# A change to a kernel

A Trainium2 kernel in raw Bass. Each change is traced through the code before it is run; then its result is given, and at the end why.

## The inputs

The reference program's inputs, by name, type and shape:

~~~text
x: float32 [2, 128, 512]
ctx_1024: float32 [2, 2048, 512]
mask_BxS2_bk0: bool [2, 2048]
L0_xattn_g1: float32 [512]
L0_xattn_b1: float32 [512]
L0_xattn_g2: float32 [512]
L0_xattn_b2: float32 [512]
L0_xattn_Wq: float32 [512, 1024]
L0_xattn_Wkv: float32 [512, 2048]
L0_xattn_Wout: float32 [1024, 512]
L0_attn_qw: float32 [512, 512]
L0_attn_kw: float32 [512, 512]
L0_attn_vw: float32 [512, 512]
L0_attn_ow: float32 [512, 512]
L0_ffn_Wg: float32 [512, 2048]
L0_ffn_bg: float32 [2048]
L0_ffn_Wu: float32 [512, 2048]
L0_ffn_bu: float32 [2048]
L0_ffn_Wd: float32 [2048, 512]
L0_ffn_bd: float32 [512]
L0_ffn_Wq: float32 [512, 512]
L0_ffn_keys: float32 [4, 64, 2, 64]
L0_ffn_down_embed: float32 [2048, 512]
L0_ffn_up_embed: float32 [2048, 512]
~~~

## The kernel

This version passes the check below. Parts that the changes do not touch are left out, as marked.

~~~python
from contextlib import ExitStack
import numpy as np
import concourse.bass as bass
from concourse import mybir
F32 = mybir.dt.float32
F32R = mybir.dt.float32r
U8 = mybir.dt.uint8
U32 = mybir.dt.uint32
ALU = mybir.AluOpType
ACT = mybir.ActivationFunctionType
AX = mybir.AxisListType
P = 128
EPS = 1e-5
HI, LO = 0, 1
def perceiver_layer(nc, x, ctx1024, mask, g1, b1, g2, b2, Wq, Wkv, Wout, qw, kw, vw, ow,
                    Wg, bg, Wu, bu, Wd, bd, fWq, keys, down, up, rope_cos, rope_sin, causal, select, out):
    B, L, D = x.shape
    N = ctx1024.shape[1]
    KD = D // P
    INNER = Wq.shape[1]
    DH = 64
    H = INNER // DH
    CW = 512
    NT = CW // P
    ROUNDS = N // CW
    HG = 4
# ... lines 27 to 29 left out
    XSC = DH ** -0.5
    SH, SD = 16, D // 16
    SSC = SD ** -0.5
    BIG = 1e30
    T2 = B * L
    F = Wg.shape[1]
    NEXP = down.shape[0]
    NK = 64
    RH = 4
    ETS = NEXP // P
    assert (B, L, D, N, F, NEXP) == (2, 128, 512, 2048, 2048, 2048)
    with ExitStack() as stack:
        def sb(name, shape, dt=F32):
            return stack.enter_context(nc.sbuf_tensor(name, shape, dt))
        def sem(name):
            return stack.enter_context(nc.semaphore(name))
        W = sb("W", [P, 16384], F32R)
        with nc.sbuf_tensor("QA", [P, 8192], F32R) as QA:
            pass
        with nc.sbuf_tensor("OTA", [P, 4096], F32R) as OTA:
            pass
        tail = sb("tail", [P, 4096])
        late = sb("late", [P, 4096])
        XA = sb("XA", [P, 8192], F32R)
        KV = sb("KV", [P, 8192], F32R)
        raw = sb("raw", [P, 2048])
        work = sb("work", [P, 2048])
        xst = sb("xst", [P, CW])
        PT = sb("PT", [P, 2, 2, CW], F32R)
        O = sb("O", [P, B, INNER])
        xres = sb("xres", [P, B, D])
# ... lines 61 to 66 stand in the diff
        rstd = sb("rstd", [P, 4])
        half = sb("half", [P, 4])
        mold = sb("mold", [P, B, H])
        mcur = sb("mcur", [P, 2, HG])
        negm = sb("negm", [P, 2, HG])
# ... lines 72 to 75 left out
        small = sb("small", [P, 64])
        pS = stack.enter_context(nc.psum_tensor("pS", [P, 2, 512], F32))
        pJ = stack.enter_context(nc.psum_tensor("pJ", [P, 2, 512], F32))
        pT = stack.enter_context(nc.psum_tensor("pT", [P, 2, 512], F32))
        pV = stack.enter_context(nc.psum_tensor("pV", [P, 512], F32))
        pX = stack.enter_context(nc.psum_tensor("pX", [P, 512], F32))
# ... lines 82 to 87 left out
        SP = work[:, 0:1024].rearrange("p (c n) -> p c n", c=2)
# ... lines 89 to 91 left out
        Of = O[:, :, :].rearrange("p b n -> p (b n)")
        Kg1, Kb1, Kg2, Kb2, Kbg, Kbu = 0, 4, 8, 12, 16, 32
        d_x = sem("d_x"); d_vec = sem("d_vec"); d_wq = sem("d_wq"); d_wkv = [sem("d_wkvA"), sem("d_wkvB")]
        d_raw = sem("d_raw"); d_mask = sem("d_mask")
        s_ident = sem("s_ident"); s_zero = sem("s_zero"); s_vt = sem("s_vt"); s_vec = sem("s_vec")
        s_wqh = sem("s_wqh"); s_wql = sem("s_wql"); s_wkvh = sem("s_wkvh"); s_wkvl = sem("s_wkvl")
        s_q = sem("s_q"); s_qh = sem("s_qh"); s_ql = sem("s_ql")
        s_stat = sem("s_stat"); s_rst = sem("s_rst"); s_lat = sem("s_lat"); s_latn = sem("s_latn"); s_bn = sem("s_bn"); s_ch = sem("s_chain")
        s_norm = sem("s_norm"); s_xtr = sem("s_xtr"); s_xh = sem("s_xh"); s_xT = sem("s_xT")
        s_mb = sem("s_mb")
        s_qk = sem("s_qk"); s_ttr = sem("s_ttr"); s_negm = sem("s_negm"); s_exp = sem("s_exp")
# ... lines 103 to 114 stand in the diff
        s_gu = sem("s_gu"); s_ge = sem("s_ge"); s_gur = sem("s_gur"); s_a = sem("s_a"); s_ah = sem("s_ah"); s_al = sem("s_al"); s_mo = sem("s_mo")
        s_dve2 = sem("s_dve2"); s_tk = sem("s_tk"); s_tke = sem("s_tke"); s_gn = sem("s_gn"); s_pl = sem("s_pl"); s_simc = sem("s_simc"); s_gt = sem("s_gt"); s_gh = sem("s_gh"); s_gl = sem("s_gl")
        s_selr = sem("s_selr"); s_iota = sem("s_iota")
        s_gd = sem("s_gd"); s_gexp = sem("s_gexp"); s_md = sem("s_md"); s_hs = sem("s_hs"); s_hs1 = sem("s_hs1"); s_dt = sem("s_dt"); s_dh = sem("s_dh"); s_dl = sem("s_dl")
        s_w = sem("s_w"); s_we = sem("s_we"); s_wr = sem("s_wr"); s_c = sem("s_c"); s_chi = sem("s_chi"); s_cl = sem("s_cl"); s_eo = sem("s_eo")
        s_ex = sem("s_ex"); s_exe = sem("s_exe"); s_fin = sem("s_fin")
        w4 = lambda w: w.rearrange("(k p) n -> p k n", p=P)
        blocks = [w4(Wout)[:, 0:4, :], w4(Wout)[:, 4:8, :], w4(qw), w4(kw), w4(vw), w4(ow), w4(fWq)]
# ... lines 123 to 128 left out
        FB = 7
        EB = FB + 12
        is_down = lambda n: n >= EB and (n - EB) % 2 == 0
        n_split = lambda n: sum(not is_down(m) for m in range(n))
        stage_of = lambda n: 0 if n < 2 else n if n < 4 else 1 - n % 2
        users = lambda n: [m for m in range(n) if stage_of(m) == stage_of(n)]
        staged = lambda n: (raw[:, :], work[:, :], late[:, 0:2048], late[:, 2048:4096])[stage_of(n)]
        slot_of = lambda n: 5 if n == 0 else (n - 1) % 4 if n < FB else (2, 3, 0, 4, 1)[(n - FB) % 5]
        slot = lambda n, part: (XA[:, 4096:8192] if slot_of(n) == 4 else XA[:, 0:4096] if slot_of(n) == 5 else W[:, 4096 * slot_of(n):4096 * slot_of(n) + 4096])[
# ... lines 138 to 148 left out
        def slot_free(eng, n):
            before = [m for m in range(n) if slot_of(m) == slot_of(n)]
            if before or slot_of(n) == 4:
                wait_used(eng, before[-1] if before else 5)
            elif n > 0:
                eng.wait_ge(s_proj, LAT + STEPS * ROUNDS)
            else:
                eng.wait_ge(s_proj, LAT + STEPS * ROUNDS - STEPS // 2)
        slot4 = lambda n, part: slot(n, part).rearrange("p (k n) -> p k n", k=4)
        def wait_staged(eng, n):
            eng.wait_ge(d_w[stage_of(n)], 16 * (len(users(n)) + 1))
        OT = OTA[:, :].rearrange("p (s c t) -> p s c t", s=2, c=8)
        HT = XA[:, 0:2048].rearrange("p (s c t) -> p s c t", s=2, c=4)
        QTs = XA[:, 2048:4096].rearrange("p (s c t) -> p s c t", s=2, c=4)
        AT = XA[:, 4096:6144].rearrange("p (s c t) -> p s c t", s=2, c=4)
        VV = XA[:, 6144:8192].rearrange("p (s b n) -> p s b n", s=2, b=B)
        KB = KV[:, :].rearrange("p (s c b h t) -> p s c b h t", s=2, c=4, b=B, h=4)
        rope = sb("rope", [P, 2, 16])
        cmask = sb("cmask", [P, P])
        QR = late[:, 0:1024].rearrange("p (b n) -> p b n", b=B)
        KR = late[:, 1024:2048].rearrange("p (b n) -> p b n", b=B)
        RTMP = late[:, 2048:3072].rearrange("p (i h e) -> p i h e", i=4, h=SH)
        SM = late[:, 3072:4096].rearrange("p (c n) -> p c n", c=2)
        hn = Of[:, 0:1024].rearrange("p (b n) -> p b n", b=B)
        an = Of[:, 1024:2048].rearrange("p (b n) -> p b n", b=B)
# ... lines 174 to 186 left out
        CM = late[:, 1536:1792]
        EXC = late[:, 1792:2048]
        EQ = late[:, 2048:4096]
        EW, MW = late[:, 2048:3072], late[:, 3072:4096]
# ... lines 191 to 196 stand in the diff
        WC = tail[:, 3072:3584].rearrange("p (c n) -> p c n", c=2)
        V8, IXF, VALS, EV, N8 = (tail[:, a:b] for a, b in ((3584, 3648), (3648, 3712), (3712, 3744), (3744, 3776), (3776, 3808)))
        ZS, OFF, EXB = tail[:, 3808:3812], tail[:, 3812:3816], tail[:, 3816:3818]
        IOTA, W8, GE = tail[:, 3818:3882], tail[:, 3882:3890], tail[:, 3890:3922]
        IX = sb("IX", [P, 64], U32)
# ... lines 202 to 225 left out
        def kv_copy(i, par, lat, s, op):
            src = pJ[:, i % 2, 0:T2 if lat else CW]
# ... lines 228 to 233 left out
        def _(sp):
# ... lines 235 to 273 left out
            for n in order:
                if n == FB + 2:
                    sp.wait_ge(s_pv2, 8)
                    sp.dma_start(EQ, select).then_inc(d_sel, 16)
                    for side in range(2):
                        sp.dma_start(xst[0:NK, 256 * side:256 * side + 256].rearrange("k (h n) -> k h n", h=RH),
                                     keys.rearrange("h k p n -> p k h n")[side]).then_inc(d_key, 16)
                if n == FB + 4:
                    sp.wait_ge(s_tt, 14)
                    sp.dma_start(hn[:, 0, :], bd.partition_broadcast(P)).then_inc(d_bd, 16)
                if n == 0:
                    sp.wait_ge(s_xtr, 4 * 2 * ROUNDS + 4)
                if n == 2:
# ... lines 287 to 298 stand in the diff
            sp.wait_ge(d_out, 16)
        @block.gpsimd
        def _(pool):
            gp = nc.gpsimd
            gp.memset(ident[:, :], 0.0).then_inc(s_ident, 1)
            gp.memset(half[:, :], -0.5).then_inc(s_zero, 1)
            gp.memset(QA[:, :].bitcast(U32), 0).then_inc(s_zero, 1)
# ... lines 306 to 315 left out
            def split_lo(n):
                pool.wait_ge(s_whi, n_split(n) + 1)
                gp.tensor_tensor(slot(n, LO), staged(n), slot(n, HI).bitcast(F32), ALU.subtract).then_inc(s_wlo, 1)
# ... lines 319 to 333 left out
            def unit(it, u, first):
# ... lines 335 to 347 left out
                else:
                    pool.wait_ge(s_alpha, U - UNITS + 1)
                    gp.tensor_tensor(lsum[:, b, hs], lsum[:, b, hs], alpha[:, par, :], ALU.mult).then_inc(s_lt, 1)
                    ov = O[:, b, 256 * g:256 * g + 256].rearrange("p (h e) -> p h e", h=HG)
# ... lines 352 to 354 left out
            def round_(it, first, last):
                for u in range(UNITS):
# ... lines 357 to 364 left out
                    unit(it, u, first)
                    if last and u == G:
                        split_lo(0)
            round_(0, True, False)
# ... lines 369 to 385 stand in the diff
            gp.iota(W8, [[-1, 8]], base=8, channel_multiplier=0, allow_small_or_imprecise_dtypes=True)
            gp.memset(delta[:, :], 0.0).then_inc(s_iota, 1)
            pool.wait_ge(s_iota, 1)
            gp.memset(delta[:, P - 1:P], 1.0).then_inc(s_iota, 1)
            split_lo(FB + 2)
            for ft in range(16):
# ... lines 392 to 399 stand in the diff
                if e >= 2:
                    pool.wait_ge(s_c, e - 1)
                gp.tensor_tensor(HS[:, e % 2, :], MW[:, 0:256], MW[:, 256:512], ALU.add).then_inc(s_hs, 1)
        @block.scalar
        def _(act):
# ... lines 405 to 410 stand in the diff
            def wkv_hi(k):
                act.wait_ge(d_wkv[k % 2], 16 * (k // 2 + 1))
                ac.activation(WKV[:, HI, k, :], (raw[:, :], Of)[k % 2], ACT.Copy).then_inc(s_wkvh, 1)
            def x_evac(e, k, c, n, kg, kb):
# ... lines 415 to 420 left out
            def split_hi(n, quarter=None):
                if not quarter:
                    wait_staged(act, n)
                    slot_free(act, n)
                cs = slice(0, 2048) if quarter is None else slice(512 * quarter, 512 * quarter + 512)
                ins = ac.activation(slot(n, HI)[:, cs], staged(n)[:, cs], ACT.Copy)
                if quarter in (None, 3):
                    ins.then_inc(s_whi, 1)
# ... lines 429 to 447 left out
            def round_(it, first, last):
# ... lines 449 to 460 left out
                for t in range(STEPS):
# ... lines 462 to 467 left out
                    ac.activation(SP[:, t % 2, 0:w], SP[:, t % 2, 0:w], ACT.Exp, bias=negm[:, par, i:i + 1],
                                  scale=XSC, accum_out=rs[:, par, i:i + 1]).then_inc(s_exp, 1)
# ... lines 470 to 485 left out
            round_(0, True, False)
            with act.Fori(1, ROUNDS) as it:
                round_(it, False, False)
            round_(ROUNDS, False, True)
# ... lines 490 to 560 stand in the diff
                if ft < 10 and j == 1:
                    act.wait_ge(s_tk, 3 * (ft // 5) + 1)
                    ac.activation(EV, EV, ACT.Exp).then_inc(s_tke, 1)
                if ft < 10 and j == 2:
                    act.wait_ge(s_tk, 3 * (ft // 5) + 2)
                    ac.activation(ZS, ZS, ACT.Ln).then_inc(s_tke, 1)
# ... lines 567 to 574 left out
            def front(e):
# ... lines 576 to 579 left out
                ac.activation(slot(n, HI)[:, 512 * (e % 4):512 * (e % 4) + 512], pS[:, 0, :], ACT.Copy).then_inc(s_dh, 1)
                act.wait_ge(s_gd, e + 1)
                if e >= 1:
                    act.wait_ge(s_md, e)
                ac.activation(EW, pJ[:, :, :].rearrange("p a n -> p (a n)"), ACT.Exp).then_inc(s_gexp, 1)
            front(0)
# ... lines 586 to 593 stand in the diff
                ac.activation(WE, pS[:, 1, 0:T2], ACT.Tanh, scale=0.5).then_inc(s_we, 1)
                act.wait_ge(s_c, e + 1)
                if e >= 2:
                    act.wait_ge(s_eo, e - 1)
                ac.activation(GT[:, e % 2, HI, :], WC[:, e % 2, :], ACT.Copy).then_inc(s_chi, 1)
        @block.vector
        def _(dve):
            ve = nc.vector
            links = [0]
            def link(ins):
                links[0] += 1
                ins.then_inc(s_ch, 1)
                dve.wait_ge(s_ch, links[0])
            def low(dst, src, hi):
                return ve.tensor_tensor(dst, src, hi.bitcast(F32), ALU.subtract)
# ... lines 609 to 624 left out
            for j in range(2):
                dve.wait_ge(s_wqh, j + 1)
                src = (raw[:, :].rearrange("p (k n) -> p k n", k=2), O[:, :, :])[j]
# ... lines 628 to 645 left out
            def round_(it, first, last):
# ... lines 647 to 662 left out
                for t in range(STEPS):
# ... lines 664 to 709 left out
                    if prep and t % 16 == 6:
                        dve.wait_ge(d_mask, 16 * r + 16)
                        passed(dve)
                        ve.tensor_scalar(MB[:, 1 - c, :], mraw[:, :], BIG, -BIG, ALU.mult, ALU.add).then_inc(s_mb, 1)
                pt_lo(STEPS - 1)
                add_output(UNITS - 1)
            round_(0, True, False)
            with dve.Fori(1, ROUNDS) as it:
# ... lines 718 to 819 stand in the diff
            for b in range(B):
                dve.wait_ge(s_sim, b + 1)
                ve.tensor_copy(SIM[:, b, :], pJ[:, b, :]).then_inc(s_simc, 1)
            dve.wait_ge(s_simc, 2)
            dve.wait_ge(d_bd, 16)
# ... lines 825 to 834 left out
            def top_sides(b):
                for s in range(2):
                    for h in range(RH):
                        col = 256 * s + NK * h
                        last = ve.max(V8v[:, s, h, :], SIM[:, b, col:col + NK])
                link(last)
                for s in range(2):
                    for h in range(RH):
                        col = 256 * s + NK * h
# ... lines 844 to 879 left out
            def place_y(b):
# ... lines 881 to 883 left out
                ve.tensor_scalar(RN[:, :, NK:P], RN[:, :, NK:P], -8.0, None, ALU.add).then_inc(s_gn, 1)
                ve.tensor_scalar(GE, IXFv[:, 0, :], float(NEXP // NK), None, ALU.is_ge)
                dve.wait_ge(s_tke, 3 * b + 3)
                link(ve.tensor_tensor(EXC, EXC, CM, ALU.mult))
                e8 = EXC.rearrange("p (n k) -> p n k", k=8)
                link(ve.tensor_tensor(e8, e8, GE.unsqueeze(2).broadcast_to([P, 32, 8]), ALU.mult))
                link(ve.tensor_reduce(EXB[:, b:b + 1], EXC, AX.X, ALU.add))
# ... lines 891 to 898 stand in the diff
                    (top_sides, top_sums, softmax_sum, place_x, place_y)[ft % 5](ft // 5)
                if ft in (6, 11):
                    b = ft // 11
                    dve.wait_ge(s_gh, b + 1)
                    low(GX[:, LO, :, b, :], pJ[:, b, :].rearrange("p (h t) -> p h t", h=RH), GX[:, HI, :, b, :]).then_inc(s_gl, 1)
# ... lines 904 to 909 left out
            def front(e):
                n = EB + 2 * (e // 4)
                cs = slice(512 * (e % 4), 512 * (e % 4) + 512)
# ... lines 913 to 920 left out
            for e in range(ETS):
# ... lines 922 to 924 left out
                link(ve.scalar_tensor_tensor(out=WR_, in0=WE, scalar=1.0, in1=pS[:, 1, 0:T2], op0=ALU.add, op1=ALU.mult))
                dve.wait_ge(s_hs, e + 1)
                if e == ETS - 1:
                    link(ve.tensor_tensor(HS[:, e % 2, :], HS[:, e % 2, :], EXT, ALU.add))
                ve.scalar_tensor_tensor(out=WC[:, e % 2, :], in0=WR_, scalar=0.5, in1=HS[:, e % 2, :],
# ... lines 930 to 935 stand in the diff
            last.then_inc(s_fin, 1)
        @block.tensor
        def _(pe):
            te = nc.tensor
            def product(dst, a, b, start, stop):
                te.matmul(dst, a(HI), b(HI), start=start, stop=False)
                te.matmul(dst, a(HI), b(LO), start=False, stop=False)
                return te.matmul(dst, a(LO), b(HI), start=False, stop=stop)
# ... lines 944 to 1043 left out
            round_(0, True, False)
            with pe.Fori(1, ROUNDS) as it:
                round_(it, False, False)
            round_(ROUNDS, False, True)
# ... lines 1048 to 1103 stand in the diff
                    last = product((pV, pX)[b][:, col:col + SD], lambda s: PT[:, n % 2, s, P * h:P * h + P],
                                   lambda s: VV[:, s, b, col:col + SD], True, True)
                last.then_inc(s_pv2, 1)
            pe.wait_ge(s_vl, 2)
            scores(0)
# ... lines 1109 to 1127 stand in the diff
                    last = product(pS[:, m // 2, T2 * (m % 2):T2 * (m % 2) + T2],
                                   lambda s: slot4(6, s)[:, k, P * m:P * m + P], lambda s: HT[:, s, k, :], k == 0, k == 3)
                if m % 2:
                    last.then_inc(s_q2, 1)
# ... lines 1132 to 1157 left out
            for ft in range(16):
# ... lines 1159 to 1172 left out
                if ft == 11:
                    pe.wait_ge(s_gl, 2)
                    pe.wait_ge(s_simc, 2)
                    for b in range(B):
                        last = te.transpose(pJ[0:1, 0, P * b:P * b + P], EXB[:, b:b + 1], ident[:, :])
                    last.then_inc(s_ex, 1)
                if ft == 12:
                    pe.wait_ge(s_exe, 1)
                    te.matmul(pJ[:, 1, 0:T2], delta[:, :], exrow[:, :], start=True, stop=True).then_inc(s_ex, 1)
# ... lines 1182 to 1193 stand in the diff
                    pe.wait_ge(s_md, e)
                for i in range(2):
                    te.matmul(pJ[:, i, :], SEL[:, e, :], GX[:, HI, 2 * i:2 * i + 2, :, :], start=True, stop=False)
                    te.matmul(pJ[:, i, :], SEL[:, e, :], GX[:, LO, 2 * i:2 * i + 2, :, :], start=False, stop=True)
                    last = te.matmul(pT[:, i, :], SEL[:, e, :], RT[:, 2 * i:2 * i + 2, :, :], start=True, stop=True)
                last.then_inc(s_gd, 1)
            def reach(e):
# ... lines 1201 to 1205 left out
                for k in range(4):
                    cs = slice(512 * j + P * k, 512 * j + P * k + P)
# ... lines 1208 to 1254 left out
~~~

## The check

Each version is built for the chip and then run in the instruction-level simulator with its race detector on. The run must end, and the outputs must be finite and agree with the reference within bounds. A version can fail by a data race, a semaphore race, a deadlock, NaN or inf, wrong values, a read of memory that it has not written, or a refusal by the build. The simulator fills memory that was never written with NaN and refuses most reads of bytes that still belong to an earlier tile.

## Change 1, to the kernel above

~~~diff
--- before.py
+++ after.py
@@ -61,6 +61,7 @@
         ident = sb("ident", [P, P])
         vrow = sb("vrow", [48, P])
         vec = sb("vec", [P, 48])
+        hbg = sb("hbg", [P, 16])
         mraw = sb("mraw", [P, CW], U8)
         st = sb("st", [P, 4, 6])
         mv = sb("mv", [P, 4, 2])
@@ -103,12 +104,12 @@
         s_proj = sem("s_proj"); s_kvh = sem("s_kvh"); s_kvl = sem("s_kvl")
         s_tr = sem("s_tr"); s_pth = sem("s_pth"); s_ptl = sem("s_ptl"); s_pv = sem("s_pv")
         s_dmt = sem("s_dmt"); s_dm = sem("s_dm"); s_alpha = sem("s_alpha"); s_lt = sem("s_lt"); s_osc = sem("s_osc"); s_ohalf = sem("s_ohalf"); s_oadd = sem("s_oadd")
-        d_w = [sem(f"d_w{i}") for i in range(4)]; d_key = sem("d_key"); d_rope = sem("d_rope"); d_sel = sem("d_sel"); d_out = sem("d_out"); d_bd = sem("d_bd")
+        d_w = [sem(f"d_w{i}") for i in range(4)]; d_key = sem("d_key"); d_rope = sem("d_rope"); d_sel = sem("d_sel"); d_out = sem("d_out"); d_bd = sem("d_bd"); d_down = [sem("d_down0"), sem("d_down1")]; s_eh = sem("s_eh"); s_el = sem("s_el")
         s_whi = sem("s_whi"); s_wlo = sem("s_wlo"); s_wuse = sem("s_wuse")
         s_src = sem("s_src")
         s_tt = sem("s_tt"); s_th = sem("s_th"); s_tl = sem("s_tl")
         s_dve = sem("s_dve"); s_ln = sem("s_ln"); s_pn = sem("s_pn")
-        s_yread = sem("s_yread")
+        s_y = sem("s_y"); s_qkv = sem("s_qkv"); s_mx = sem("s_mx")
         s_vh = sem("s_vh"); s_vl = sem("s_vl"); s_rope = sem("s_rope"); s_kz = sem("s_kz")
         s_sc = sem("s_sc"); s_sm = sem("s_sm"); s_se = sem("s_se"); s_pt2 = sem("s_pt2"); s_p2h = sem("s_p2h"); s_p2l = sem("s_p2l"); s_pv2 = sem("s_pv2")
         s_kt = sem("s_kt"); s_kh = sem("s_kh"); s_kl = sem("s_kl"); s_q2 = sem("s_q2"); s_q2h = sem("s_q2h"); s_q2l = sem("s_q2l"); s_sim = sem("s_sim")
@@ -191,6 +192,7 @@
         GN = tail[:, 0:512].rearrange("p (h n) -> p h n", h=RH)
         RN = tail[:, 512:1024].rearrange("p (h n) -> p h n", h=RH)
         ME = tail[:, 1024:1536].rearrange("p (c n) -> p c n", c=2)
+        MG, MS = tail[:, 2048:2560].rearrange("p (c n) -> p c n", c=2), tail[:, 2816:3072]
         MA = tail[:, 1536:2048].rearrange("p (c n) -> p c n", c=2)
         HS = tail[:, 2048:2560].rearrange("p (c n) -> p c n", c=2)
         WE, WR_ = tail[:, 2560:2816], tail[:, 2816:3072]
@@ -287,12 +289,20 @@
                     sp.wait_ge(s_qk, STEPS * (ROUNDS + 1))
                 if n == 4:
                     sp.wait_ge(s_tr, STEPS * (ROUNDS + 1))
-                if users(n):
-                    m = users(n)[-1]
-                    if is_down(m):
-                        sp.wait_ge(s_dt, 4 * ((m - EB) // 2 + 1))
-                    else:
-                        sp.wait_ge(s_wlo, n_split(m) + 1)
+                if is_down(n):
+                    q = (n - EB) // 2
+                    for j in range(2):
+                        if q == 0 and j == 0:
+                            sp.wait_ge(s_wlo, n_split(users(n)[-1]) + 1)
+                        elif q > 0:
+                            sp.wait_ge(s_dt, 4 * q - 2 + 2 * j)
+                        sp.dma_start(raw[:, 1024 * j:1024 * j + 1024].rearrange("p (k n) -> p k n", k=2),
+                                     blocks[n][:, 2 * j:2 * j + 2, :]).then_inc(d_down[j], 16)
+                    continue
+                if n > EB + 3:
+                    sp.wait_ge(s_el, n - EB - 3)
+                elif users(n):
+                    sp.wait_ge(s_wlo, n_split(users(n)[-1]) + 1)
                 sp.dma_start(staged(n).rearrange("p (k n) -> p k n", k=4), blocks[n]).then_inc(d_w[stage_of(n)], 16)
             sp.wait_ge(s_fin, 1)
             sp.dma_start(out.rearrange("b p d -> p b d"), an).then_inc(d_out, 16)
@@ -369,17 +379,19 @@
             with pool.Fori(1, ROUNDS) as it:
                 round_(it, False, False)
             round_(ROUNDS, False, True)
-            def row_rstd(i):
-                pool.wait_ge(s_ln, i + 1)
-                gp.tensor_scalar(rstd[:, 0:2], mv[:, 0:2, 1], EPS, None, ALU.add).then_inc(s_rst, 1)
-                pool.wait_ge(s_rst, 2 + 2 * ROUNDS + i + 1)
-                gp.tensor_tensor(rstd[:, 0:2], rstd[:, 0:2], half[:, 0:2], ALU.pow).then_inc(s_pn, 1)
+            def row_rstd(i, b):
+                pool.wait_ge(s_ln, 2 * i + b + 1)
+                gp.tensor_scalar(rstd[:, b:b + 1], mv[:, b:b + 1, 1], EPS, None, ALU.add).then_inc(s_rst, 1)
+                pool.wait_ge(s_rst, 2 + 2 * ROUNDS + 2 * i + b + 1)
+                gp.tensor_tensor(rstd[:, b:b + 1], rstd[:, b:b + 1], half[:, b:b + 1], ALU.pow).then_inc(s_pn, 1)
             for n in range(1, 4):
                 split_lo(n)
-            row_rstd(0)
+            for b in range(B):
+                row_rstd(0, b)
             for n in range(4, FB + 2):
                 split_lo(n)
-            row_rstd(1)
+            for b in range(B):
+                row_rstd(1, b)
             pool.wait_ge(s_pv2, 8)
             gp.memset(KV[:, 0:1024].bitcast(U32), 0).then_inc(s_kz, 1)
             gp.iota(IOTA, [[1, NK]], base=0, channel_multiplier=0, allow_small_or_imprecise_dtypes=True)
@@ -392,8 +404,6 @@
                 for n in tile_splits(ft):
                     split_lo(n)
             for e in range(ETS):
-                if e % 4 == 2 and e < ETS - 4:
-                    split_lo(EB + 2 * (e // 4) + 3)
                 pool.wait_ge(s_md, e + 1)
                 gp.tensor_tensor(MW[:, 0:512], MW[:, 0:512], MW[:, 512:1024], ALU.add).then_inc(s_hs1, 1)
                 pool.wait_ge(s_hs1, e + 1)
@@ -405,6 +415,8 @@
             ac = nc.scalar
             act.wait_ge(s_vt, 1)
             ac.activation(vec[:, :], pX[:, 0:48], ACT.Copy).then_inc(s_vec, 1)
+            act.wait_ge(s_vec, 1)
+            ac.mul(hbg[:, :], vec[:, Kbg:Kbg + 16], 0.5)
             act.wait_ge(d_wq, 32)
             ac.activation(WQ[:, HI, 0:2, :], raw[:, :].rearrange("p (k n) -> p k n", k=2), ACT.Copy).then_inc(s_wqh, 1)
             ac.activation(WQ[:, HI, 2:4, :], O[:, :, :], ACT.Copy).then_inc(s_wqh, 1)
@@ -490,71 +502,89 @@
             split_hi(1, 3)
             split_hi(2)
             nb = [0]
-            def transposed_hi(dst, n_banks):
-                for cc in range(n_banks):
-                    act.wait_ge(s_tt, nb[0] + 1)
-                    ac.activation(dst[:, HI, 2 * cc:2 * cc + 2, :], pT[:, nb[0] % 2, :].rearrange("p (c t) -> p c t", c=2),
-                                  ACT.Copy).then_inc(s_th, 1)
-                    nb[0] += 1
-            transposed_hi(OT, 4)
+            def transposed_hi(dst, b, c0=0):
+                act.wait_ge(s_tt, nb[0] + 1)
+                ac.activation(dst[:, HI, c0:c0 + 4, L * b:L * b + L], pT[:, nb[0] % 2, :].rearrange("p (c t) -> p c t", c=4),
+                              ACT.Copy).then_inc(s_th, 1)
+                nb[0] += 1
+            for b in range(B):
+                transposed_hi(OT, b)
+                transposed_hi(OT, b, 4)
             split_hi(3)
-            transposed_hi(HT, 2)
             split_hi(4)
-            split_hi(5)
-            split_hi(6)
-            act.wait_ge(s_wuse, 5)
-            for b in range(B):
+            def values_hi(b):
+                if b == 0:
+                    act.wait_ge(s_qkv, 3)
+                else:
+                    act.wait_ge(s_wuse, 5)
                 ac.activation(VV[:, HI, b, :], (pV, pX)[b][:, :], ACT.Copy).then_inc(s_vh, 1)
-            transposed_hi(QTs, 2)
-            split_hi(7)
-            act.wait_ge(s_kz, 1)
-            for cc in range(2):
+            def keys_hi(b):
                 act.wait_ge(s_tt, nb[0] + 1)
+                if b == 0:
+                    act.wait_ge(s_kz, 1)
                 for h in range(4):
                     rows = slice(SD * h, SD * h + SD)
-                    last = ac.activation(KB[rows, HI, 2 * cc:2 * cc + 2, :, h, :],
-                                         pT[rows, nb[0] % 2, :].rearrange("p (c b t) -> p c b t", c=2, b=B), ACT.Copy)
+                    last = ac.activation(KB[rows, HI, :, b, h, :], pT[rows, nb[0] % 2, :].rearrange("p (c t) -> p c t", c=4), ACT.Copy)
                 last.then_inc(s_th, 1)
                 nb[0] += 1
+            transposed_hi(HT, 0)
+            transposed_hi(HT, 1)
+            split_hi(5)
+            values_hi(0)
+            transposed_hi(QTs, 0)
+            keys_hi(0)
+            values_hi(1)
+            transposed_hi(QTs, 1)
+            keys_hi(1)
+            split_hi(6)
             def p_hi(n):
                 act.wait_ge(s_pt2, n + 1)
                 if n >= 2:
                     act.wait_ge(s_pv2, n - 1)
                 ac.activation(PT[:, n % 2, HI, :], pJ[:, n % 2, :], ACT.Copy).then_inc(s_p2h, 1)
             for n in range(8):
-                act.wait_ge(s_sm, n + 1)
-                ac.activation(SM[:, n % 2, :], SM[:, n % 2, :], ACT.Exp, scale=SSC).then_inc(s_se, 1)
+                act.wait_ge(s_mx, n + 1)
+                for i in range(4):
+                    last = ac.activation(SM[:, n % 2, P * i:P * i + P], SM[:, n % 2, P * i:P * i + P], ACT.Exp,
+                                         bias=negm[:, n % 2, i:i + 1], scale=SSC, accum_out=small[:, 4 * n + i:4 * n + i + 1])
+                last.then_inc(s_se, 1)
                 if n >= 1:
                     p_hi(n - 1)
                 if n == 3:
+                    split_hi(7)
+                if n == 5:
                     split_hi(8)
+                if n == 6:
+                    transposed_hi(AT, 0)
             p_hi(7)
-            transposed_hi(AT, 2)
-            transposed_hi(HT, 2)
+            transposed_hi(AT, 1)
+            transposed_hi(HT, 0)
             act.wait_ge(s_kt, 1)
             act.wait_ge(s_kz, 2)
-            kz = pV[:, 0:256].rearrange("p (m n) -> p m n", m=4)
+            kz = pJ[:, 1, 0:256].rearrange("p (m n) -> p m n", m=4)
             ac.activation(KBk[0:NK, HI, :, 0:NK], kz[0:NK], ACT.Copy)
             ac.activation(KBk[NK:P, HI, :, NK:P], kz[NK:P], ACT.Copy).then_inc(s_kh, 1)
+            transposed_hi(HT, 1)
             for j in range(2):
                 act.wait_ge(s_q2, j + 1)
                 ac.activation(QT2[:, HI, 2 * j:2 * j + 2, :], pS[:, j, :].rearrange("p (m t) -> p m t", m=2), ACT.Copy).then_inc(s_q2h, 1)
             act.wait_ge(d_sel, 16)
             ac.activation(KV[:, 1024:3072], EQ, ACT.Copy).then_inc(s_selr, 1)
             split_hi(FB + 2)
-            def gate_silu(ft):
+            def gate_tanh(ft):
                 act.wait_ge(s_gu, ft + 1)
                 if ft >= 2:
                     act.wait_ge(s_a, ft - 1)
-                ac.activation(ME[:, ft % 2, :], pS[:, ft % 2, 0:T2], ACT.Silu, bias=vec[:, Kbg + ft:Kbg + ft + 1]).then_inc(s_ge, 1)
-            gate_silu(0)
+                ac.activation(MG[:, ft % 2, :], pS[:, ft % 2, 0:T2], ACT.Identity, bias=hbg[:, ft:ft + 1], scale=0.5)
+                ac.activation(ME[:, ft % 2, :], pS[:, ft % 2, 0:T2], ACT.Tanh, bias=hbg[:, ft:ft + 1], scale=0.5).then_inc(s_ge, 1)
+            gate_tanh(0)
             for ft in range(16):
                 act.wait_ge(s_a, ft + 1)
                 if ft >= 2:
                     act.wait_ge(s_mo, ft - 1)
                 ac.activation(ACTT[:, ft % 2, HI, :], MA[:, ft % 2, :], ACT.Copy).then_inc(s_ah, 1)
                 if ft < 15:
-                    gate_silu(ft + 1)
+                    gate_tanh(ft + 1)
                 for n in tile_splits(ft):
                     split_hi(n)
                 j = ft % 5
@@ -586,8 +616,13 @@
             for e in range(ETS):
                 if e + 1 < ETS:
                     front(e + 1)
-                if e % 4 == 2 and e < ETS - 4:
-                    split_hi(EB + 2 * (e // 4) + 3)
+                if e % 4 >= 2 and e < ETS - 4:
+                    n, j = EB + 2 * (e // 4) + 3, e % 4 - 2
+                    if j == 0:
+                        wait_staged(act, n)
+                        slot_free(act, n)
+                    cs = slice(1024 * j, 1024 * j + 1024)
+                    ac.activation(slot(n, HI)[:, cs], staged(n)[:, cs], ACT.Copy).then_inc(s_eh, 1)
                 act.wait_ge(s_w, e + 1)
                 if e >= 1:
                     act.wait_ge(s_c, e)
@@ -718,102 +753,122 @@
                 round_(it, False, False)
             round_(ROUNDS, False, True)
             nb = [0]
-            def transposed_lo(dst, n_banks):
-                for cc in range(n_banks):
-                    dve.wait_ge(s_th, nb[0] + 1)
-                    low(dst[:, LO, 2 * cc:2 * cc + 2, :], pT[:, nb[0] % 2, :].rearrange("p (c t) -> p c t", c=2),
-                        dst[:, HI, 2 * cc:2 * cc + 2, :]).then_inc(s_tl, 1)
-                    nb[0] += 1
-            def add_rows(i):
-                dve.wait_ge(s_wuse, (2, 6)[i])
-                for b in range(B):
-                    last = ve.tensor_tensor(xres[:, b, :], pS[:, b, :], xres[:, b, :], ALU.add)
-                last.then_inc(s_yread, 1)
-                dve.wait_ge(s_yread, i + 1)
-                for b in range(B):
-                    last = ve.bn_stats(st[:, b, :], xres[:, b, :])
-                link(last)
-                for b in range(B):
-                    last = ve.bn_aggr(mv[:, b, :], st[:, b, :])
-                last.then_inc(s_ln, 1)
-                dve.wait_ge(s_ln, i + 1)
-                dve.wait_ge(s_pn, i + 1)
-                for b in range(B):
-                    last = ve.tensor_scalar(hn[:, b, :], xres[:, b, :], mv[:, b, 0:1], rstd[:, b:b + 1], ALU.subtract, ALU.mult)
-                last.then_inc(s_src, 1)
+            def transposed_lo(dst, b, c0=0):
+                dve.wait_ge(s_th, nb[0] + 1)
+                hi = dst[:, HI, c0:c0 + 4, L * b:L * b + L]
+                low(dst[:, LO, c0:c0 + 4, L * b:L * b + L], pT[:, nb[0] % 2, :].rearrange("p (c t) -> p c t", c=4), hi).then_inc(s_tl, 1)
+                nb[0] += 1
+            def add_rows(i, b):
+                if b == 0:
+                    dve.wait_ge(s_y, i + 1)
+                else:
+                    dve.wait_ge(s_wuse, (2, 6)[i])
+                y = (pS[:, b, :], (pV, pX)[b][:, :])[i]
+                link(ve.tensor_tensor(xres[:, b, :], y, xres[:, b, :], ALU.add))
+                link(ve.bn_stats(st[:, b, :], xres[:, b, :]))
+                ve.bn_aggr(mv[:, b, :], st[:, b, :]).then_inc(s_ln, 1)
+            def norm_rows(i, b):
+                dve.wait_ge(s_ln, 2 * i + b + 1)
+                dve.wait_ge(s_pn, 2 * i + b + 1)
+                ve.tensor_scalar(hn[:, b, :], xres[:, b, :], mv[:, b, 0:1], rstd[:, b:b + 1], ALU.subtract, ALU.mult).then_inc(s_src, 1)
             dve.wait_ge(s_osc, UNITS * (ROUNDS + 1))
             dve.wait_ge(s_oadd, UNITS * (ROUNDS + 1))
             link(ve.reciprocal(small[:, 0:32], lsum[:, :, :].rearrange("p b h -> p (b h)")))
-            ov = Of.rearrange("p (h e) -> p h e", e=DH)
-            ve.tensor_tensor(ov, ov, small[:, 0:32].unsqueeze(2).broadcast_to([P, B * H, DH]), ALU.mult).then_inc(s_src, 1)
-            transposed_lo(OT, 4)
+            for b in range(B):
+                ov = O[:, b, :].rearrange("p (h e) -> p h e", e=DH)
+                ve.tensor_tensor(ov, ov, small[:, H * b:H * b + H].unsqueeze(2).broadcast_to([P, H, DH]), ALU.mult).then_inc(s_src, 1)
+            for b in range(B):
+                transposed_lo(OT, b)
+                transposed_lo(OT, b, 4)
             dve.wait_ge(s_pv, STEPS * (ROUNDS + 1))
             ve.memset(KV[:, :].bitcast(U32), 0).then_inc(s_kz, 1)
-            add_rows(0)
-            transposed_lo(HT, 2)
+            add_rows(0, 0)
+            norm_rows(0, 0)
+            add_rows(0, 1)
+            transposed_lo(HT, 0)
+            norm_rows(0, 1)
             dve.wait_ge(d_rope, 48)
             dve.wait_ge(s_wlo, 4)
-            for m, (bank, R) in enumerate(((pS, QR), (pJ, KR))):
-                dve.wait_ge(s_wuse, m + 3)
-                for b in range(B):
-                    z = bank[:, b, :].rearrange("p (h e two) -> p h e two", h=SH, two=2)
-                    r = R[:, b, :].rearrange("p (h e two) -> p h e two", h=SH, two=2)
-                    cos = rope[:, 0, :].unsqueeze(1).broadcast_to([P, SH, SD // 2])
-                    sin = rope[:, 1, :].unsqueeze(1).broadcast_to([P, SH, SD // 2])
-                    ve.tensor_tensor(RTMP[:, 0], z[:, :, :, 0], cos, ALU.mult)
-                    ve.tensor_tensor(RTMP[:, 1], z[:, :, :, 1], sin, ALU.mult)
-                    ve.tensor_tensor(RTMP[:, 2], z[:, :, :, 0], sin, ALU.mult)
-                    link(ve.tensor_tensor(RTMP[:, 3], z[:, :, :, 1], cos, ALU.mult))
-                    ve.tensor_tensor(r[:, :, :, 0], RTMP[:, 0], RTMP[:, 1], ALU.subtract)
-                    ve.tensor_tensor(r[:, :, :, 1], RTMP[:, 2], RTMP[:, 3], ALU.add).then_inc(s_rope, 1)
-                    dve.wait_ge(s_rope, 2 * m + b + 1)
-            for b in range(B):
+            def rotate(m, b):
+                if b == 0:
+                    dve.wait_ge(s_qkv, m + 1)
+                else:
+                    dve.wait_ge(s_wuse, m + 3)
+                z = (pS, pJ)[m][:, b, :].rearrange("p (h e two) -> p h e two", h=SH, two=2)
+                r = (QR, KR)[m][:, b, :].rearrange("p (h e two) -> p h e two", h=SH, two=2)
+                cos = rope[:, 0, :].unsqueeze(1).broadcast_to([P, SH, SD // 2])
+                sin = rope[:, 1, :].unsqueeze(1).broadcast_to([P, SH, SD // 2])
+                ve.tensor_tensor(RTMP[:, 0], z[:, :, :, 0], cos, ALU.mult)
+                ve.tensor_tensor(RTMP[:, 1], z[:, :, :, 1], sin, ALU.mult)
+                ve.tensor_tensor(RTMP[:, 2], z[:, :, :, 0], sin, ALU.mult)
+                link(ve.tensor_tensor(RTMP[:, 3], z[:, :, :, 1], cos, ALU.mult))
+                ve.tensor_tensor(r[:, :, :, 0], RTMP[:, 0], RTMP[:, 1], ALU.subtract)
+                ve.tensor_tensor(r[:, :, :, 1], RTMP[:, 2], RTMP[:, 3], ALU.add).then_inc(s_rope, 1)
+                dve.wait_ge(s_rope, 2 * b + m + 1)
+            def values_lo(b):
                 dve.wait_ge(s_vh, b + 1)
                 low(VV[:, LO, b, :], (pV, pX)[b][:, :], VV[:, HI, b, :]).then_inc(s_vl, 1)
-            transposed_lo(QTs, 2)
-            for cc in range(2):
+            def keys_lo(b):
                 dve.wait_ge(s_th, nb[0] + 1)
                 for h in range(4):
                     rows = slice(SD * h, SD * h + SD)
-                    last = low(KB[rows, LO, 2 * cc:2 * cc + 2, :, h, :],
-                               pT[rows, nb[0] % 2, :].rearrange("p (c b t) -> p c b t", c=2, b=B),
-                               KB[rows, HI, 2 * cc:2 * cc + 2, :, h, :])
+                    last = low(KB[rows, LO, :, b, h, :], pT[rows, nb[0] % 2, :].rearrange("p (c t) -> p c t", c=4),
+                               KB[rows, HI, :, b, h, :])
                 last.then_inc(s_tl, 1)
                 nb[0] += 1
-            def p_lo(n):
-                dve.wait_ge(s_se, n + 1)
-                b, c = n // 4, n % 4
-                ve.tensor_reduce(small[:, 16 * b + 4 * c:16 * b + 4 * c + 4], SM[:, n % 2, :].rearrange("p (h t) -> p h t", h=4),
-                                 AX.X, ALU.add)
-                dve.wait_ge(s_p2h, n + 1)
-                low(PT[:, n % 2, LO, :], pJ[:, n % 2, :], PT[:, n % 2, HI, :]).then_inc(s_p2l, 1)
-            for n in range(8):
-                sm = SM[:, n % 2, :].rearrange("p (h t) -> p h t", h=4)
+            rotate(0, 0)
+            transposed_lo(HT, 1)
+            rotate(1, 0)
+            values_lo(0)
+            transposed_lo(QTs, 0)
+            keys_lo(0)
+            rotate(0, 1)
+            rotate(1, 1)
+            values_lo(1)
+            transposed_lo(QTs, 1)
+            keys_lo(1)
+            def row_max(n):
                 dve.wait_ge(s_sc, n + 1)
                 if n >= 2:
                     dve.wait_ge(s_pt2, n - 1)
-                link(ve.tensor_tensor(sm, pS[:, n % 2, :].rearrange("p (h t) -> p h t", h=4),
-                                      cmask[:, :].unsqueeze(1).broadcast_to([P, 4, P]), ALU.add))
-                link(ve.tensor_reduce(small[:, 32:36], sm, AX.X, ALU.max))
-                ve.tensor_tensor(sm, sm, small[:, 32:36].unsqueeze(2).broadcast_to([P, 4, P]), ALU.subtract).then_inc(s_sm, 1)
+                for i in range(4):
+                    last = ve.tensor_tensor_reduce(out=SM[:, n % 2, P * i:P * i + P], in0=pS[:, n % 2, P * i:P * i + P],
+                                                   in1=cmask[:, :], scale=1.0, scalar=-3e38, op0=ALU.add, op1=ALU.max,
+                                                   accum_out=mcur[:, n % 2, i:i + 1])
+                last.then_inc(s_sm, 1)
+                dve.wait_ge(s_sm, n + 1)
+                ve.tensor_scalar(negm[:, n % 2, :], mcur[:, n % 2, :], -SSC, None, ALU.mult).then_inc(s_mx, 1)
+            def p_lo(n):
+                dve.wait_ge(s_p2h, n + 1)
+                low(PT[:, n % 2, LO, :], pJ[:, n % 2, :], PT[:, n % 2, HI, :]).then_inc(s_p2l, 1)
+            def norm_heads(b):
+                dve.wait_ge(s_se, 4 * b + 4)
+                link(ve.reciprocal(small[:, 32 + 16 * b:48 + 16 * b], small[:, 16 * b:16 * b + 16]))
+                dve.wait_ge(s_pv2, 4 * b + 4)
+                ve.tensor_tensor(an[:, b, :].rearrange("p (h e) -> p h e", e=SD),
+                                 (pV, pX)[b][:, :].rearrange("p (h e) -> p h e", e=SD),
+                                 small[:, 32 + 16 * b:48 + 16 * b].unsqueeze(2).broadcast_to([P, SH, SD]), ALU.mult).then_inc(s_src, 1)
+            for n in range(8):
+                row_max(n)
                 if n >= 1:
                     p_lo(n - 1)
+                if n == 5:
+                    norm_heads(0)
+                if n == 6:
+                    transposed_lo(AT, 0)
             p_lo(7)
-            dve.wait_ge(s_p2l, 8)
-            link(ve.reciprocal(small[:, 0:32], small[:, 0:32]))
-            dve.wait_ge(s_pv2, 8)
-            for b in range(B):
-                last = ve.tensor_tensor(an[:, b, :].rearrange("p (h e) -> p h e", e=SD),
-                                        (pV, pX)[b][:, :].rearrange("p (h e) -> p h e", e=SD),
-                                        small[:, 16 * b:16 * b + 16].unsqueeze(2).broadcast_to([P, SH, SD]), ALU.mult)
-            last.then_inc(s_src, 1)
-            transposed_lo(AT, 2)
-            add_rows(1)
-            transposed_lo(HT, 2)
+            norm_heads(1)
+            add_rows(1, 0)
+            transposed_lo(AT, 1)
+            norm_rows(1, 0)
+            add_rows(1, 1)
+            transposed_lo(HT, 0)
+            norm_rows(1, 1)
             dve.wait_ge(s_kh, 1)
-            kz = pV[:, 0:256].rearrange("p (m n) -> p m n", m=4)
+            kz = pJ[:, 1, 0:256].rearrange("p (m n) -> p m n", m=4)
             low(KBk[0:NK, LO, :, 0:NK], kz[0:NK], KBk[0:NK, HI, :, 0:NK])
             low(KBk[NK:P, LO, :, NK:P], kz[NK:P], KBk[NK:P, HI, :, NK:P]).then_inc(s_kl, 1)
+            transposed_lo(HT, 1)
             for j in range(2):
                 dve.wait_ge(s_q2h, j + 1)
                 low(QT2[:, LO, 2 * j:2 * j + 2, :], pS[:, j, :].rearrange("p (m t) -> p m t", m=2), QT2[:, HI, 2 * j:2 * j + 2, :]).then_inc(s_q2l, 1)
@@ -891,8 +946,10 @@
             dve.wait_ge(s_iota, 2)
             for ft in range(16):
                 dve.wait_ge(s_ge, ft + 1)
+                link(ve.scalar_tensor_tensor(out=MS, in0=ME[:, ft % 2, :], scalar=1.0, in1=MG[:, ft % 2, :],
+                                             op0=ALU.add, op1=ALU.mult))
                 ve.scalar_tensor_tensor(out=MA[:, ft % 2, :], in0=pS[:, ft % 2, T2:2 * T2], scalar=vec[:, Kbu + ft:Kbu + ft + 1],
-                                        in1=ME[:, ft % 2, :], op0=ALU.add, op1=ALU.mult).then_inc(s_a, 1)
+                                        in1=MS, op0=ALU.add, op1=ALU.mult).then_inc(s_a, 1)
                 dve.wait_ge(s_ah, ft + 1)
                 low(ACTT[:, ft % 2, LO, :], MA[:, ft % 2, :], ACTT[:, ft % 2, HI, :]).then_inc(s_al, 1)
                 if ft < 10:
@@ -930,6 +987,11 @@
                                         op0=ALU.mult, op1=ALU.mult).then_inc(s_c, 1)
                 dve.wait_ge(s_chi, e + 1)
                 low(GT[:, e % 2, LO, :], WC[:, e % 2, :], GT[:, e % 2, HI, :]).then_inc(s_cl, 1)
+                if e % 4 >= 2 and e < ETS - 4:
+                    n, j = EB + 2 * (e // 4) + 3, e % 4 - 2
+                    cs = slice(1024 * j, 1024 * j + 1024)
+                    dve.wait_ge(s_eh, 2 * (e // 4) + j + 1)
+                    low(slot(n, LO)[:, cs], staged(n)[:, cs], slot(n, HI)[:, cs]).then_inc(s_el, 1)
             dve.wait_ge(s_eo, ETS)
             for b in range(B):
                 last = ve.tensor_tensor(an[:, b, :], (pV, pX)[b][:, :], an[:, b, :], ALU.add)
@@ -1048,56 +1110,70 @@
             pe.wait_ge(s_ptl, STEPS * (ROUNDS + 1))
             pe.wait_ge(s_oadd, UNITS * (ROUNDS + 1))
             nb = [0]
-            def transpose_rows(src, n_banks, ready):
-                pe.wait_ge(s_src, ready)
-                for cc in range(n_banks):
-                    if nb[0] >= 2:
-                        pe.wait_ge(s_tl, nb[0] - 1)
-                    for ci in range(2):
-                        for b in range(B):
-                            col = P * (2 * cc + ci)
-                            last = te.transpose(pT[:, nb[0] % 2, P * (2 * ci + b):P * (2 * ci + b) + P],
-                                                src[:, b, col:col + P], ident[:, :])
-                    last.then_inc(s_tt, 1)
-                    nb[0] += 1
+            def transpose_rows(src, b, ready, count, c0=0):
+                pe.wait_ge(ready, count)
+                if nb[0] >= 2:
+                    pe.wait_ge(s_tl, nb[0] - 1)
+                for c in range(4):
+                    last = te.transpose(pT[:, nb[0] % 2, P * c:P * c + P], src[:, b, P * (c0 + c):P * (c0 + c) + P], ident[:, :])
+                last.then_inc(s_tt, 1)
+                nb[0] += 1
             def weight_ready(n):
-                pe.wait_ge(s_wlo, n_split(n) + 1)
-            def rows(dst, src, n, k0=0, start=True, stop=True):
-                for b in range(B):
-                    for k in range(4):
-                        last = product(dst(b), lambda s: src[:, s, k0 + k, L * b:L * b + L], lambda s: slot4(n, s)[:, k, :],
-                                       start and k == 0, stop and k == 3)
-                return last.then_inc(s_wuse, 1)
-            transpose_rows(O, 4, 1)
-            pe.wait_ge(s_tl, 4)
-            weight_ready(0)
-            rows(lambda b: pS[:, b, :], OT, 0, 0, True, False)
-            weight_ready(1)
-            rows(lambda b: pS[:, b, :], OT, 1, 4, False, True)
-            transpose_rows(hn, 2, 2)
+                if n > EB + 1:
+                    pe.wait_ge(s_el, n - EB - 1)
+                else:
+                    pe.wait_ge(s_wlo, n_split(n) + 1)
+            def rows(dst, src, b, n, k0=0, start=True, stop=True):
+                for k in range(4):
+                    last = product(dst, lambda s: src[:, s, k0 + k, L * b:L * b + L], lambda s: slot4(n, s)[:, k, :],
+                                   start and k == 0, stop and k == 3)
+                return last
+            for b in range(B):
+                transpose_rows(O, b, s_src, b + 1)
+                transpose_rows(O, b, s_src, b + 1, 4)
+            for b in range(B):
+                pe.wait_ge(s_tl, 2 * b + 2)
+                for n in range(2):
+                    weight_ready(n)
+                    last = rows(pS[:, b, :], OT, b, n, 4 * n, n == 0, n == 1)
+                    if b == 1:
+                        last.then_inc(s_wuse, 1)
+                    elif n == 1:
+                        last.then_inc(s_y, 1)
+            def project_rows(m, b):
+                weight_ready(2 + m)
+                rows((pS[:, b, :], pJ[:, b, :], (pV, pX)[b][:, :])[m], HT, b, 2 + m).then_inc(s_wuse if b == 1 else s_qkv, 1)
+            transpose_rows(hn, 0, s_src, 3)
+            pe.wait_ge(s_tl, 5)
+            project_rows(0, 0)
+            transpose_rows(hn, 1, s_src, 4)
+            project_rows(1, 0)
+            project_rows(2, 0)
+            transpose_rows(QR, 0, s_rope, 1)
             pe.wait_ge(s_tl, 6)
-            for m, dst in enumerate((lambda b: pS[:, b, :], lambda b: pJ[:, b, :], lambda b: (pV, pX)[b][:, :])):
-                weight_ready(2 + m)
-                rows(dst, HT, 2 + m)
-            pe.wait_ge(s_rope, 2)
-            transpose_rows(QR, 2, 2)
-            pe.wait_ge(s_rope, 4)
-            transpose_rows(KR, 2, 2)
-            pe.wait_ge(s_tl, 10)
+            project_rows(0, 1)
+            transpose_rows(KR, 0, s_rope, 2)
+            project_rows(1, 1)
+            project_rows(2, 1)
+            transpose_rows(QR, 1, s_rope, 3)
+            transpose_rows(KR, 1, s_rope, 4)
             def scores(n):
                 b, c = n // 4, n % 4
+                if c == 0:
+                    pe.wait_ge(s_tl, 8 + 2 * b)
                 if n >= 2:
                     pe.wait_ge(s_sm, n - 1)
                 product(pS[:, n % 2, :], lambda s: QTs[:, s, c, L * b:L * b + L],
                         lambda s: KB[:, s, c, b, :, :], True, True).then_inc(s_sc, 1)
-            def probs_values(n):
-                b, c = n // 4, n % 4
+            def transpose_probs(n):
                 pe.wait_ge(s_se, n + 1)
                 if n >= 2:
                     pe.wait_ge(s_p2l, n - 1)
                 for h in range(4):
                     last = te.transpose(pJ[:, n % 2, P * h:P * h + P], SM[:, n % 2, P * h:P * h + P], ident[:, :])
                 last.then_inc(s_pt2, 1)
+            def probs_values(n):
+                b, c = n // 4, n % 4
                 pe.wait_ge(s_p2l, n + 1)
                 for h in range(4):
                     col = SD * (4 * c + h)
@@ -1109,19 +1185,26 @@
             for n in range(8):
                 if n + 1 < 8:
                     scores(n + 1)
-                probs_values(n)
-            transpose_rows(an, 2, 3)
+                transpose_probs(n)
+                if n >= 1:
+                    probs_values(n - 1)
+                if n == 5:
+                    transpose_rows(an, 0, s_src, 5)
+                if n == 6:
+                    pe.wait_ge(s_tl, 11)
+                    weight_ready(5)
+                    rows(pV[:, :], AT, 0, 5).then_inc(s_y, 1)
+            probs_values(7)
+            transpose_rows(an, 1, s_src, 6)
             pe.wait_ge(s_tl, 12)
-            pe.wait_ge(s_sm, 8)
-            weight_ready(5)
-            rows(lambda b: pS[:, b, :], AT, 5)
-            transpose_rows(hn, 2, 4)
+            rows(pX[:, :], AT, 1, 5).then_inc(s_wuse, 1)
+            transpose_rows(hn, 0, s_src, 7)
             pe.wait_ge(d_key, 32)
             for m in range(4):
-                last = te.transpose(pV[:, NK * m:NK * m + NK], xst[0:NK, P * m:P * m + P], ident[0:NK, 0:NK])
+                last = te.transpose(pJ[:, 1, NK * m:NK * m + NK], xst[0:NK, P * m:P * m + P], ident[0:NK, 0:NK])
             last.then_inc(s_kt, 1)
+            transpose_rows(hn, 1, s_src, 8)
             pe.wait_ge(s_tl, 14)
-            pe.wait_ge(s_yread, 2)
             weight_ready(6)
             for m in range(4):
                 for k in range(4):
@@ -1182,12 +1265,12 @@
             def front(e):
                 q, j = e // 4, e % 4
                 n = EB + 2 * q
-                if j == 0:
-                    wait_staged(pe, n)
+                if j % 2 == 0:
+                    pe.wait_ge(d_down[j // 2], 16 * q + 16)
                 if e >= 1:
                     pe.wait_ge(s_dl, e)
                 for k in range(4):
-                    last = te.transpose(pS[:, 0, P * k:P * k + P], staged(n)[:, 512 * j + P * k:512 * j + P * k + P], ident[:, :])
+                    last = te.transpose(pS[:, 0, P * k:P * k + P], raw[:, 512 * j + P * k:512 * j + P * k + P], ident[:, :])
                 last.then_inc(s_dt, 1)
                 if e >= 1:
                     pe.wait_ge(s_gexp, e)
~~~

### Trace

1. Hunks in order.
 - `hbg` [P,16] is added. Semaphores `d_down[2]`, `s_eh`, `s_el`, `s_y`, `s_qkv`, `s_mx` are added and `s_yread` goes.
 - `MG` = tail 2048:2560 (HS columns) and `MS` = tail 2816:3072 (WR_ columns).
 - SP loads each down block as two halves of `raw`; reloads of late up blocks wait on `s_el`.
 - Pool: `row_rstd(i, b)` per batch; the expert-loop `split_lo` goes.
 - ACT: `hbg`, per-batch transposes, exp with bias and accum, `gate_tanh`, half splits.
 - DVE: per-batch rows, `row_max`, `norm_heads`, `MS`, `s_el` halves.
 - PE: per-batch order, y in pV/pX, key transposes in `pJ[:, 1]`, `d_down` waits.

2. Does the pT counter name the same item on three engines? PE: O0, O0, O1, O1, hn0, hn1, QR0, KR0, QR1, KR1, an0, an1, hn0, hn1, indices 0 to 13. ACT: OT four times, HT0, HT1, QTs0, keys0, QTs1, keys1, AT0, AT1, HT0, HT1. DVE has the same list. Index nb waits `s_tl` >= nb-1, so the bank's previous tenant nb-2 has been read by DVE. Waits 5, 6, 8, 10, 11, 12, 14 each cover the operand used next.

3. First projection. `norm_rows(0, 0)` overwrites `hn[:, 0]`, inside `O[:, 0]`. Could PE still be transposing it? `add_rows(0, 0)` waits `s_y` >= 1, on a PE matmul after those transposes; the Trainium skill (tensor engine) says matmuls complete in program order. Batch 1 matmuls then write `pS[:, 1]` while DVE reads `pS[:, 0]`: separate 2 KiB banks. HT lands on block 0's slot, XA 0:4096, but after `s_tt` >= 5, which PE reaches past all block 0 matmuls.

4. Counts. `s_wuse` rises on batch 1 only: blocks 0 and 1 give 1, 2; projections 3, 4, 5; block 5 gives 6. The waits `(2, 6)[i]`, `m + 3` and 5 match. `s_qkv` is 1, 2, 3. `s_src` is O 1, 2; hn 3, 4; an 5, 6; hn 7, 8, as PE waits. `s_rst` adds one per `row_rstd`, matching `2 * i + b + 1`. `s_rope` `2 * b + m + 1` follows rotate order (0,0), (1,0), (0,1), (1,1).

5. Does the middle lock up? `project_rows(2, 0)` needs `s_wlo` >= 5, so Pool past `row_rstd(0, 1)`, so `add_rows(0, 1)`, which needs only `s_wuse` 2. ACT runs `split_hi(4)` before HT0. `split_hi(5)` needs slot 0 released by block 1, already past. DVE's `transposed_lo(HT, 1)` needs hn1, transposed after `project_rows(0, 0)`, which is what `rotate(0, 0)` waited for. No cycle.

6. Scores reuse pS and pJ. `s_tl` >= 8 comes from `keys_lo(0)`, before `rotate(0, 1)` and `rotate(1, 1)`; could `scores(1)` overwrite `pS[:, 1]` early? The retained `pe.wait_ge(s_vl, 2)` closes it: `values_lo(1)` follows both rotates on DVE.

7. Softmax, n=0: four reductions write SM[0] and mcur[0]; `s_sm` 1 is waited; negm gives `s_mx` 1; ACT exps with sums in small 0:4. At n=2, `s_pt2` >= 1 means PE consumed SM[0], and PE had waited `s_se` >= 1, so ACT has finished with negm[0]. The value is exp(SSC*s - SSC*max), as before. Small columns 0:32 held the earlier reciprocal, whose readers precede on DVE, ordered to ACT through `s_mx`.

8. Trips 5 to 7. DVE n=5: `norm_heads(0)` wants `s_pv2` 4, given by `probs_values(3)` in PE trip 4. PE trip 5 then takes `s_src` 5. At trip 6 PE needs `s_tl` 11: DVE has `row_max(6)` (scores(6) issued at 5), `p_lo(5)`, then AT0, whose HI copy ACT makes at n=6 after `p_hi(5)`. Then `rows(pV...)` overwrites pV, already read by `norm_heads(0)`. Last trip: `s_pv2` 8, `s_src` 6, pX likewise free.

9. Keys move to `pJ[:, 1]`. Its last reader is `p_lo(7)`, and PE passed `s_p2l` 8 in `probs_values(7)`. The next pJ writer, the similarity product, is left out; its KBk LO operand is the output of the op raising `s_kl`. The removed `s_sm` 8 and `s_yread` 2 waits guarded pS: `s_tl` >= 14 comes from DVE after `row_max(7)` and after both `add_rows(1, ·)`. ACT's `s_kz` 2 follows `row_rstd(1, 1)`, which needs `s_wuse` 6, already issued by PE.

10. Gate. `MG` = 0.5x + 0.5b and `ME` = tanh of the same, so (ME+1)*MG is silu(x+b). One increment sits on the second ACTIVATE; the skill (tensor engine) calls ScalarE's queue strict FIFO, but is finishing covered? The kernel's own KBk pair raises `s_kh` only on its second ACTIVATE in the same way, and the PSUM page says an engine-attached update fires on completion; in-order completion on ACT is read from those two, not stated outright. `hbg` carries no increment either, yet later ACT increments pass through DVE and PE chains before `gate_tanh(0)`. For ft=2, `s_a` >= 1 frees MG[0]; MS is rewritten only after `s_ah`, which follows `s_a`.

11. MG against HS: Pool writes HS after `s_md` 1 and `s_hs1`; `s_md`'s increment is left out, but it is DVE expert work fed by `s_gexp`. The last MG read is inside `link`, waited. WR_ is rewritten by DVE itself after MS was consumed and `s_ah` 16. Any other tail names in lines 174 to 186 are unseen.

12. Down halves, EB=19: q=1 waits `s_dt` 2 then 4, exactly fronts 0,1 and 2,3, which read raw 0:1024 and 1024:2048. q=3 waits 10 and 12. PE waits `d_down[j // 2]` at 16q+16. Each half has its own semaphore, one load in flight.

13. Up halves: e=2,3 split block 22, e=6,7 block 24, e=10,11 block 26. `s_el` reaches 2, 4, 6; `weight_ready` asks n-20 = 2, 4, 6, and reloads 24 and 26 ask 2, 4. Block 22 reloads over 20 on `s_wlo`. DVE's LO write comes after `s_eh`, hence after ACT's `slot_free`. Could SP block? Block 21's second half needs front(3), which ACT runs before `wait_staged(22)` at e=2; PE's front(3) needs no block 22.

14. Space grows 64 bytes of payload; the total cannot be formed. `tensor_tensor_reduce` takes one PSUM and one SBUF input starting at partition 0, within VectorE's one-PSUM-input rule.

15. No fault is established. The riskiest new access is `scores(1)` over `pS[:, 1]`, closed by `pe.wait_ge(s_vl, 2)`; residual doubt is unseen tail aliases and the SBUF total. The forecast is that the version passes.

Verdict before the run: it passes the check (chance of passing: 79 in 100).

### Result

The version passed the check.

## Why change 1 passed

A near version failed with a semaphore race:

~~~text
SemaphoreRace: PE (I-9069) waits for semaphore $156 d_down >= 48, which can be met by SP (I-177) (incremented it to 48) and also by SP (I-179) (incremented it to 64): on hardware the wait may pass after either.
~~~

From that version to this one:

~~~diff
--- before.py
+++ after.py
@@ -105,5 +105,5 @@
         s_tr = sem("s_tr"); s_pth = sem("s_pth"); s_ptl = sem("s_ptl"); s_pv = sem("s_pv")
         s_dmt = sem("s_dmt"); s_dm = sem("s_dm"); s_alpha = sem("s_alpha"); s_lt = sem("s_lt"); s_osc = sem("s_osc"); s_ohalf = sem("s_ohalf"); s_oadd = sem("s_oadd")
-        d_w = [sem(f"d_w{i}") for i in range(4)]; d_key = sem("d_key"); d_rope = sem("d_rope"); d_sel = sem("d_sel"); d_out = sem("d_out"); d_bd = sem("d_bd"); d_down = sem("d_down"); s_eh = sem("s_eh"); s_el = sem("s_el")
+        d_w = [sem(f"d_w{i}") for i in range(4)]; d_key = sem("d_key"); d_rope = sem("d_rope"); d_sel = sem("d_sel"); d_out = sem("d_out"); d_bd = sem("d_bd"); d_down = [sem("d_down0"), sem("d_down1")]; s_eh = sem("s_eh"); s_el = sem("s_el")
         s_whi = sem("s_whi"); s_wlo = sem("s_wlo"); s_wuse = sem("s_wuse")
         s_src = sem("s_src")
@@ -298,5 +298,5 @@
                             sp.wait_ge(s_dt, 4 * q - 2 + 2 * j)
                         sp.dma_start(raw[:, 1024 * j:1024 * j + 1024].rearrange("p (k n) -> p k n", k=2),
-                                     blocks[n][:, 2 * j:2 * j + 2, :]).then_inc(d_down, 16)
+                                     blocks[n][:, 2 * j:2 * j + 2, :]).then_inc(d_down[j], 16)
                     continue
                 if n > EB + 3:
@@ -1267,5 +1267,5 @@
                 n = EB + 2 * q
                 if j % 2 == 0:
-                    pe.wait_ge(d_down, 16 * (e // 2 + 1))
+                    pe.wait_ge(d_down[j // 2], 16 * q + 16)
                 if e >= 1:
                     pe.wait_ge(s_dl, e)
~~~

The place most easily broken is the loading of a down block as two halves of `raw`, because two loads can then be in flight together. For q=1, SP issues the first half after `s_dt` 2 and the second after `s_dt` 4. PE's front(3) gives the fourth increment, so at front(4) both halves may still be landing.

In the near version both added 16 to one `d_down`, and PE waited for `16 * (e // 2 + 1)`, which is 48 at e=4. The message names exactly that: `d_down >= 48` can be met by SP (I-177), which brought it to 48, and by SP (I-179), which brought it to 64.

Here the increments go to `.then_inc(d_down[j], 16)` and PE waits with `pe.wait_ge(d_down[j // 2], 16 * q + 16)`. At e=4 that is `d_down[0] >= 32`. The next load on `d_down[0]`, for q=2, waits for `s_dt` 6, which needs front(4) and front(5), both after that wait. So only one load can meet each wait.

The message shows that two DMAs sharing one semaphore can fill each other's count when a wait takes less than their total, and the Trainium skill's DMA page advises one semaphore for each in-flight slot. The near version was not run on a chip.

The trace in hindsight. The forecast was right. Step 12 decided it: it computed the `s_dt` gates, 2 then 4 for q=1 and 10 then 12 for q=3, and noted that each half has its own semaphore. It did not spell out that both halves can be in flight at PE's wait, and step 15 ranked `scores(1)` as the riskier place.



The pass settles the SBUF total and, for the simulator, the unseen tail aliases that step 15 left open. Step 9 left the similarity product to unprinted lines, and step 10 inferred in-order completion on ScalarE; the check raised nothing at either, which says nothing about the chip.

To carry over. When one staged load is split into parts that can be in flight together, check for each wait which other DMA could add to the same semaphore before the wait passes. Each part that is waited for on its own while another, not ordered after that wait or after the increments that the wait counts, may be in flight needs its own semaphore, with its next load ordered in that way.
